# Early loading of the first edge lines, a separate turn count for restaging gather indices, and a new order of vector work in the put and final loops

A Trainium2 kernel in raw Bass, reviewed for correctness before it was run.

## The reference

~~~python
import numpy as np
import jax
import jax.numpy as jnp
def _softmax(x, axis=-1):
    return jax.nn.softmax(x, axis=axis)
def _gelu(x):
    return jax.nn.gelu(x, approximate=True)
def _silu(x):
    return jax.nn.silu(x)
def _sigmoid(x):
    return jax.nn.sigmoid(x)
def _layernorm(x, axis=-1, eps=1e-05):
    m = jnp.mean(x, axis=axis, keepdims=True)
    v = jnp.var(x, axis=axis, keepdims=True)
    return (x - m) / jnp.sqrt(v + eps)
def _scatter_add(tgt, idx, src, axis=0):
    return tgt.at[idx].add(src)
def _segment_sum(src, seg, n):
    return jax.ops.segment_sum(src, seg, n)
kernel_name = 'mk_gnn_resnorm_d2_gnn_r32_44449a'
def setup_inputs(seed: int=0):
    np.random.seed(seed)
    _w = jnp.asarray
    def _rec_inputs():
        import jax
        import jax.numpy as jnp
        _gk = jax.random.key(seed)
        x = -0.0001006 + 1 * jax.random.normal(jax.random.fold_in(_gk, 1), (50000, 96), jnp.float32)
        src = jax.random.randint(jax.random.fold_in(_gk, 2), (25000,), 0, 50000, jnp.int32)
        dst = jax.random.randint(jax.random.fold_in(_gk, 3), (25000,), 0, 50000, jnp.int32)
        _o = jnp.argsort(dst, stable=True)
        src = src[_o]
        dst = dst[_o]
        edge_attr_32 = 0.000196303 + 1.00016 * jax.random.normal(jax.random.fold_in(_gk, 12), (25000, 32), jnp.float32)
        return (x, src, dst, edge_attr_32)
    x, src, dst, edge_attr_32 = _rec_inputs()
    def _L0_gnn_setup():
        import jax, jax.numpy as jnp
        import numpy as np
        N, E = (50000, 25000)
        DIN = DOUT = 96
        DE = 32
        def _egnn_conv(x, src, dst, edge_attr, W_msg, W_edge, W_root, b):
            msg = x[src] @ W_msg + edge_attr @ W_edge
            agg = jax.ops.segment_max(msg, dst, num_segments=x.shape[0])
            agg = jnp.where(jnp.isneginf(agg), 0.0, agg)
            return agg + x @ W_root + b
        key = jax.random.key(seed)
        ks = jax.random.split(key, 10)
        rn = lambda k, sh, sc: jax.random.normal(k, sh, jnp.float32) * sc
        return {'X': rn(ks[0], (N, DIN), 1.0), 'edge_index': jax.random.randint(ks[1], (2, E), 0, N, jnp.int32), 'edge_attr': rn(ks[2], (E, DE), 1.0), 'W1_msg': rn(ks[3], (DIN, DOUT), DIN ** (-0.5)), 'W1_edge': rn(ks[4], (DE, DOUT), DE ** (-0.5)), 'W1_root': rn(ks[5], (DIN, DOUT), DIN ** (-0.5)), 'b1': jnp.zeros((DOUT,), jnp.float32), 'W2_msg': rn(ks[6], (DOUT, DOUT), DOUT ** (-0.5)), 'W2_edge': rn(ks[7], (DE, DOUT), DE ** (-0.5)), 'W2_root': rn(ks[8], (DOUT, DOUT), DOUT ** (-0.5)), 'b2': jnp.zeros((DOUT,), jnp.float32)}
    _L0_gnn_all = _L0_gnn_setup()
    _L0_gnn_in = {k: v for k, v in _L0_gnn_all.items() if k in ('W1_msg', 'W1_edge', 'W1_root', 'b1', 'W2_msg', 'W2_edge', 'W2_root', 'b2')}
    del _L0_gnn_all
    def _L1_gnn_setup():
        import jax, jax.numpy as jnp
        import numpy as np
        N_NODES = 50000
        N_EDGES = 25000
        D_MODEL = 96
        HEADS = 4
        key = jax.random.key(seed)
        ks = jax.random.split(key, 6)
        scale = 1.0 / np.sqrt(D_MODEL)
        return {'embeds': jax.random.normal(ks[0], (N_NODES, D_MODEL), dtype=jnp.float32), 'qW': jax.random.normal(ks[1], (D_MODEL, D_MODEL), dtype=jnp.float32) * scale, 'kW': jax.random.normal(ks[2], (D_MODEL, D_MODEL), dtype=jnp.float32) * scale, 'vW': jax.random.normal(ks[3], (D_MODEL, D_MODEL), dtype=jnp.float32) * scale, 'rows': jax.random.randint(ks[4], (N_EDGES,), 0, N_NODES, dtype=jnp.int32), 'cols': jax.random.randint(ks[5], (N_EDGES,), 0, N_NODES, dtype=jnp.int32)}
    _L1_gnn_all = _L1_gnn_setup()
    _L1_gnn_in = {k: v for k, v in _L1_gnn_all.items() if k in ('qW', 'kW', 'vW')}
    del _L1_gnn_all
    return {'x': x, 'src': src, 'dst': dst, 'edge_attr_32': edge_attr_32, 'L0_gnn_W1_msg': _L0_gnn_in['W1_msg'], 'L0_gnn_W1_edge': _L0_gnn_in['W1_edge'], 'L0_gnn_W1_root': _L0_gnn_in['W1_root'], 'L0_gnn_b1': _L0_gnn_in['b1'], 'L0_gnn_W2_msg': _L0_gnn_in['W2_msg'], 'L0_gnn_W2_edge': _L0_gnn_in['W2_edge'], 'L0_gnn_W2_root': _L0_gnn_in['W2_root'], 'L0_gnn_b2': _L0_gnn_in['b2'], 'L1_gnn_qW': _L1_gnn_in['qW'], 'L1_gnn_kW': _L1_gnn_in['kW'], 'L1_gnn_vW': _L1_gnn_in['vW']}
def reference(x, src, dst, edge_attr_32, L0_gnn_W1_msg, L0_gnn_W1_edge, L0_gnn_W1_root, L0_gnn_b1, L0_gnn_W2_msg, L0_gnn_W2_edge, L0_gnn_W2_root, L0_gnn_b2, L1_gnn_qW, L1_gnn_kW, L1_gnn_vW):
    import jax
    import jax.numpy as jnp
    def _L0_gnn_ref(X, edge_index, edge_attr, W1_msg, W1_edge, W1_root, b1, W2_msg, W2_edge, W2_root, b2):
        import jax, jax.numpy as jnp
        import numpy as np
        N, E = (50000, 25000)
        DIN = DOUT = 96
        DE = 32
        def _egnn_conv(x, src, dst, edge_attr, W_msg, W_edge, W_root, b):
            msg = x[src] @ W_msg + edge_attr @ W_edge
            agg = jax.ops.segment_max(msg, dst, num_segments=x.shape[0])
            agg = jnp.where(jnp.isneginf(agg), 0.0, agg)
            return agg + x @ W_root + b
        src, dst = (edge_index[0], edge_index[1])
        c1 = jax.nn.leaky_relu(_egnn_conv(X, src, dst, edge_attr, W1_msg, W1_edge, W1_root, b1))
        c2 = jax.nn.leaky_relu(_egnn_conv(c1, src, dst, edge_attr, W2_msg, W2_edge, W2_root, b2))
        return c2
    def _L1_gnn_ref(embeds, qW, kW, vW, rows, cols):
        import jax, jax.numpy as jnp
        import numpy as np
        N_NODES = 50000
        N_EDGES = 25000
        D_MODEL = 96
        HEADS = 4
        nvar, d = embeds.shape
        dh = d // HEADS
        e = rows.shape[0]
        q = (embeds[rows] @ qW).reshape(e, HEADS, dh)
        k = (embeds[cols] @ kW).reshape(e, HEADS, dh)
        v = (embeds[cols] @ vW).reshape(e, HEADS, dh)
        scores = jnp.clip(jnp.einsum('ehd,ehd->eh', q, k), -10.0, 10.0)
        exp_s = jnp.exp(scores)
        norms = jax.ops.segment_sum(exp_s, rows, num_segments=nvar)[rows]
        w = exp_s / (norms + 1e-08)
        res = jax.ops.segment_sum(w[:, :, None] * v, rows, num_segments=nvar).reshape(nvar, d)
        return embeds + res
    edge_index = jnp.stack([src, dst])
    x = _layernorm(x + _L0_gnn_ref(x, edge_index, edge_attr_32, L0_gnn_W1_msg, L0_gnn_W1_edge, L0_gnn_W1_root, L0_gnn_b1, L0_gnn_W2_msg, L0_gnn_W2_edge, L0_gnn_W2_root, L0_gnn_b2), axis=-1)
    x = _layernorm(x + _L1_gnn_ref(x, L1_gnn_qW, L1_gnn_kW, L1_gnn_vW, src, dst), axis=-1)
    return x
_drawn_inputs = setup_inputs
def setup_inputs(seed=0):
    import zlib
    import numpy as np
    out = dict(_drawn_inputs(seed))
    spreads = {'L0_gnn_b1': (0.0, 0.1), 'L0_gnn_b2': (0.0, 0.1)}
    factors = {}
    for name, (base, spread) in spreads.items():
        noise = np.random.default_rng([zlib.crc32(name.encode()), seed]).standard_normal(out[name].shape)
        drawn = base * np.exp(spread * noise) if base else spread * noise
        out[name] = jnp.asarray(drawn.astype(out[name].dtype))
    for name, factor in factors.items():
        out[name] = (out[name] * factor).astype(out[name].dtype)
    return out
~~~

## The kernel before

This version passed the check below.

Parts that the change does not touch are left out, as marked.

~~~python
import concourse.bass as bass
from concourse import mybir
from contextlib import ExitStack
F32 = mybir.dt.float32
I32 = mybir.dt.int32
ALU = mybir.AluOpType
ACT = mybir.ActivationFunctionType
AX = mybir.AxisListType
class Step:
    def __init__(self, eng, turn, k, kept, last):
        self.eng, self.turn, self.k, self.kept, self.last = eng, turn, k, kept, last
        self.u = k % 2
    def back(self, n):
        return Step(self.eng, self.turn, self.k - n, self.kept, self.last)
    def exists(self):
        return not isinstance(self.turn, int) or 0 <= 2 * self.turn + self.k < self.last
    def of_turn(self, mult, plus):
        if isinstance(self.turn, int):
            return self.turn * mult + plus
        if (mult, plus) not in self.kept:
            self.kept[mult, plus] = self.eng.snap(self.turn * mult + plus)
        return self.kept[mult, plus]
    def value(self, mult, plus):
        return self.of_turn(2 * mult, self.k * mult + plus)
    def at(self, plus):
        return self.value(1, plus)
    def uses(self, plus, each):
        return self.of_turn(each, (self.k // 2 + plus) * each)
def wait(eng, s, value):
    if isinstance(value, int) and value <= 0:
        return
    eng.wait_ge(s, value)
def pipeline(eng, groups, lag, body):
    first = (lag + 3) // 2
    for g in range(2 * first):
        body(Step(eng, g // 2, g % 2, {}, groups))
    with eng.Fori(first, groups // 2) as t:
        kept = {}
        for k in range(2):
            body(Step(eng, t, k, kept, groups))
    for g in range(groups, groups + lag):
        body(Step(eng, g // 2, g % 2, {}, groups))
def gnn_program(nc, x, x_columns, edge_attr, src_tiles, dst_tiles, dst_next_tiles, src_line, dst_line,
                w_msg, w_edge, w_root, bias, w_q, w_k, w_v, out):
    N, D = x.shape
    E, DE = edge_attr.shape
    P = 125
    TILES = E // P
    TG = 4
    GROUPS = TILES // TG
    GE = TG * P
    ROWS = N // (GROUPS * P)
    HALF = ROWS // 2
    BLOCK = P * ROWS
    LAST_ROWS = 20
    LAST_BLOCK = P * LAST_ROWS
    LAST_BLOCKS = N // LAST_BLOCK
    HEADS = 4
    DH = D // HEADS
    DV = D + HEADS
    SLOTS = 2 * TG
    SPARE = SLOTS * P
    SPLIT = 80
    SLOPE = 0.01
    EPS = 1e-5
    NORM_EPS = 1e-8
    CLIP = 10.0
    NEG = -3.0e38
    STEP = 3.0e33
# ... lines 70 to 72 left out
    y1_table = nc.dram_tensor("y1_table", (N + SPARE, D), F32, kind="Internal").ap()
    z2x_table = nc.dram_tensor("z2x_table", (N + SPARE, 2 * D), F32, kind="Internal").ap()
    z2_rows = z2x_table.rearrange("n (two d) -> (n two) d", two=2)
    x1_table = nc.dram_tensor("x1_table", (N, D), F32, kind="Internal").ap()
    sum_table = nc.dram_tensor("sum_table", (N + SPARE, DV), F32, kind="Internal").ap()
    ctx = ExitStack()
    with ctx:
        def sb(name, shape, dt=F32):
            return ctx.enter_context(nc.sbuf_tensor(name, shape, dt))
        def sem(name):
            return ctx.enter_context(nc.semaphore(name))
        def pair(name):
            return [sem(f"{name}_{u}") for u in range(2)]
        bank = [ctx.enter_context(nc.psum_tensor(f"bank{i}", [128, 512], F32)) for i in range(8)]
# ... lines 87 to 170 left out
        last_squares = carve(LAST_ROWS)
        last_mean2 = carve(2, LAST_ROWS)
        last_var = carve(2, LAST_ROWS)
        last_std = carve(2, LAST_ROWS)
        last_rstd = carve(2, LAST_ROWS)
        last_shift = carve(2, LAST_ROWS)
        loaded = sem("loaded")
        zero_set = sem("zero_set")
# ... lines 179 to 181 left out
        attr_in = sem("attr_in")
        consts_made = sem("consts_made")
        index_steps = sem("index_steps")
        puts_made = sem("puts_made")
        means_made = sem("means_made")
        centered = sem("centered")
        sp_turns = sem("sp_turns")
        pool_turns = sem("pool_turns")
        class Layer:
            def __init__(self, n):
                self.n = n
                self.idx_staged = sem(f"layer{n}_idx_staged")
                self.nodes_leaky = sem(f"layer{n}_nodes_leaky")
                self.rows_kept = sem(f"layer{n}_rows_kept")
                self.restaged = sem(f"layer{n}_restaged")
                self.feat_done = sem(f"layer{n}_feat_done")
                self.featT_made = sem(f"layer{n}_featT_made")
                self.dst_scaled = sem(f"layer{n}_dst_scaled")
                self.cut_made = sem(f"layer{n}_cut_made")
                self.msg_done = sem(f"layer{n}_msg_done")
                self.max_done = sem(f"layer{n}_max_done")
                self.back_done = sem(f"layer{n}_back_done")
                self.put_staged = sem(f"layer{n}_put_staged")
                self.nodeT_done = pair(f"layer{n}_nodeT_done")
                self.nodeT_made = pair(f"layer{n}_nodeT_made")
                self.root_done = pair(f"layer{n}_root_done")
                self.y_made = pair(f"layer{n}_y_made")
                self.gathered = pair(f"layer{n}_gathered")
                self.dst_in = pair(f"layer{n}_dst_in")
                self.nodes_in = pair(f"layer{n}_nodes_in")
                self.y_stored = pair(f"layer{n}_y_stored")
                self.put_done = pair(f"layer{n}_put_done")
        class Attention:
            def __init__(self):
# ... lines 216 to 249 left out
        class LastLoop:
            def __init__(self):
# ... lines 252 to 264 left out
                self.stored = pair("last_stored")
        layers = [Layer(0), Layer(1)]
        att = Attention()
        last = LastLoop()
        sames_counted = sem("sames_counted")
        sames_in = pair("sames_in")
        NODE_DMAS = 32
        GATHERED = 16 * TG
        BOTH_GATHERED = 2 * GATHERED
        ALL_PUT = GATHERED * GROUPS // 2
        ALL_NODES = NODE_DMAS * GROUPS // 2
        LOADS = 14
        def node_parts(table, row, rows=ROWS, columns=slice(None)):
            v = table[bass.ds(row, P * rows), columns].rearrange("(p r) d -> p r d", r=rows)
            return [(v[a:b], a, b) for a, b in ((0, SPLIT), (SPLIT, P))]
        block = ctx.enter_context(nc.Block())
        @block.sync
        def _(sp):
            loads = [(wqkv[:, 0:D], w_q), (wqkv[:, D:2 * D], w_k), (wqkv[:, 2 * D:3 * D], w_v),
                     (src_i[:, 0:TILES], src_tiles), (dst_i[:, 0:TILES], dst_tiles), (next_i[:, :], dst_next_tiles)]
            for n in range(2):
                loads += [(wcat[n][0:D, :], w_msg[n]), (wcat[n][D:D + DE, :], w_edge[n]), (wroot[n][:, :], w_root[n]),
                          (bias_b[n][:, :], bias[n][None, :].to_broadcast([P, D]))]
            assert len(loads) == LOADS
            for to, of in loads[3:6] + loads[0:3] + loads[6:]:
                sp.dma_start(to, of).then_inc(loaded, 16)
            sp.wait_ge(zero_set, 1)
            for table, width in ((y1_table, D), (z2x_table[:, 0:D], D), (sum_table, DV)):
                sp.dma_start(table[N:N + SPARE, :].rearrange("(p r) d -> p r d", r=SLOTS),
                             zeros[:, :, 0:width]).then_inc(spares_zeroed, 16)
            for L in layers:
                n = L.n
                def take(s, L=L, n=n):
                    if s.exists():
                        node, u = s.value(BLOCK, 0), s.u
                        if n == 0:
                            wait(sp, L.root_done[1], s.at(-1))
                            sp.sem_inc(sp_turns, 1)
                            sp.dma_start(x_cols[:, u, :], x_columns[:, bass.ds(node, BLOCK)]).then_inc(L.nodes_in[u], 16)
                            sp.dma_start(kept_rows[:, bass.ds(s.value(TG, 0), TG), D:D + DE],
                                         edge_attr[bass.ds(s.value(GE, 0), GE), :].rearrange("(j p) d -> p j d", p=P)
                                         ).then_inc(attr_in, 16)
                        else:
                            wait(sp, L.nodeT_done[1], s.at(-1))
                            for v, lo, hi in node_parts(y1_table, node):
                                sp.dma_start(node_in[lo:hi, u], v).then_inc(L.nodes_in[u], 16)
                    b = s.back(2)
                    if b.exists():
                        node = b.value(BLOCK, 0)
                        wait(sp, L.y_made[1], b.at(1))
                        for v, lo, hi in node_parts(y1_table if n == 0 else z2x_table, node, columns=slice(0, D)):
                            sp.dma_start(v, y_out[lo:hi, b.u]).then_inc(L.y_stored[b.u], 16)
                if n == 1:
                    for u in range(2):
                        sp.wait_ge(layers[0].put_done[u], ALL_PUT)
                pipeline(sp, GROUPS, 2, take)
                def put_loads(s, L=L, n=n):
                    edge, node = s.value(GE, 0), s.value(BLOCK, 0)
                    wait(sp, L.dst_scaled, s.at(-1))
                    sp.sem_inc(sp_turns, 1)
                    sp.dma_start(dst_row[:, s.u, :], dst_line[bass.ds(edge, GE + 1)][None, :].to_broadcast([D, GE + 1])
                                 ).then_inc(L.dst_in[s.u], 16)
                    if n == 0:
                        wait(sp, sames_counted, s.at(-1))
                        sp.sem_inc(sp_turns, 1)
                        sp.dma_start(src_row[:, s.u, :], src_line[bass.ds(edge, GE)][None, :].to_broadcast([128, GE])
                                     ).then_inc(sames_in[s.u], 16)
                        sp.dma_start(z2x_table[bass.ds(node, BLOCK), D:2 * D],
                                     x[bass.ds(node, BLOCK), :]).then_inc(x_copied, 16)
                    else:
                        for v, lo, hi in node_parts(sum_table, node):
                            sp.dma_start(v, zeros[lo:hi]).then_inc(sums_zeroed, 16)
                pipeline(sp, GROUPS, 0, put_loads)
            for u in range(2):
                sp.wait_ge(layers[1].put_done[u], ALL_PUT)
            sp.wait_ge(x_copied, 16 * GROUPS)
            sp.wait_ge(sames_counted, GROUPS)
            def attend(s):
                if s.exists():
                    node, edge = s.value(BLOCK, 0), s.value(GE, 0)
                    wait(sp, att.nodes_made, s.at(-1))
                    for v, lo, hi in node_parts(z2x_table, node):
                        sp.dma_start(nodes_zx[lo:hi, s.u], v).then_inc(att.nodes_in[s.u], 16)
                    wait(sp, att.same_made, s.at(-1))
                    sp.sem_inc(sp_turns, 1)
                    sp.dma_start(src_row[:, s.u, :], src_line[bass.ds(edge, GE)][None, :].to_broadcast([128, GE])
                                 ).then_inc(att.src_in[s.u], 16)
                b = s.back(3)
                if b.exists():
                    node = b.value(BLOCK, 0)
                    wait(sp, att.x1_made, b.at(1))
                    for v, lo, hi in node_parts(x1_table, node):
                        sp.dma_start(v, y_out[lo:hi, b.u]).then_inc(att.x1_stored[b.u], 16)
            pipeline(sp, GROUPS, 3, attend)
# ... lines 359 to 379 left out
        def _(pool):
            nc.gpsimd.memset(zeros[:], 0.0).then_inc(zero_set, 1)
            nc.gpsimd.memset(ident[:], 0.0).then_inc(consts_made, 1)
            nc.gpsimd.memset(earlier[:], 1.0).then_inc(consts_made, 1)
            nc.gpsimd.memset(src_i[:, TILES:], 0)
            nc.gpsimd.memset(dst_i[:, TILES:], 0)
# ... lines 386 to 389 left out
            nc.gpsimd.memset(mean_of[:], 1.0 / D).then_inc(consts_made, 1)
            pool.wait_ge(consts_made, 4)
            nc.gpsimd.affine_select(out=ident[:], in_=ident[:], compare_op=ALU.not_equal, fill=1.0, base=0,
                                    pattern=[[-1, 128]], channel_multiplier=1).then_inc(consts_made, 1)
            nc.gpsimd.affine_select(out=earlier[:], in_=earlier[:], compare_op=ALU.is_gt, fill=0.0, base=0,
                                    pattern=[[P, TG], [-1, GE]], channel_multiplier=1).then_inc(consts_made, 1)
            def scatter(s, table, rows, done):
                for j in range(TG):
                    at = s.u * TG + j
                    pool.indirect_dma_start(
                        out=table, in_=rows[:, s.u, j, :], in_offset=None,
                        out_offset=bass.IndirectOffsetOnAxis(ap=put_idx[:, at:at + 1], axis=0),
                        compute_op=ALU.add).then_inc(done[s.u], 16)
            for L in layers:
                if L.n == 1:
                    for u in range(2):
                        pool.wait_ge(layers[0].put_done[u], ALL_PUT)
                def take(s, L=L, table=(x, y1_table)[L.n]):
                    wait(pool, L.rows_kept, s.at(-1))
                    wait(pool, L.idx_staged, s.at(1))
                    pool.sem_inc(pool_turns, 1)
                    for j in range(TG):
                        at = s.u * TG + j
                        pool.indirect_dma_start(
                            out=gath[:, s.u, j, 0:D], out_offset=None, in_=table[0:N, :],
                            in_offset=bass.IndirectOffsetOnAxis(ap=take_src[:, at:at + 1], axis=0),
                        ).then_inc(L.gathered[s.u], 16)
                pipeline(pool, GROUPS, 0, take)
                for u in range(2):
                    pool.wait_ge(L.y_stored[u], ALL_NODES)
                pool.wait_ge(spares_zeroed, 16 * 3)
                def put_rows_in(s, L=L, table=(y1_table, z2_rows)[L.n]):
                    wait(pool, L.put_staged, s.at(1))
                    pool.sem_inc(pool_turns, 1)
                    scatter(s, table, put_rows, L.put_done)
                pipeline(pool, GROUPS, 0, put_rows_in)
            for u in range(2):
                pool.wait_ge(layers[1].put_done[u], ALL_PUT)
            pool.wait_ge(x_copied, 16 * GROUPS)
            pool.wait_ge(sums_zeroed, NODE_DMAS * GROUPS)
            def attend(s):
                if s.exists():
                    wait(pool, att.ends_made, s.at(-1))
                    wait(pool, att.idx_staged, s.at(1))
                    pool.sem_inc(pool_turns, 1)
                    for j in range(2 * TG):
                        idx = take_src if j < TG else take_dst
                        at = s.u * TG + j % TG
                        pool.indirect_dma_start(
                            out=ends[:, s.u, j, :], out_offset=None, in_=z2x_table[0:N, :],
                            in_offset=bass.IndirectOffsetOnAxis(ap=idx[:, at:at + 1], axis=0),
                        ).then_inc(att.gathered[s.u], 16)
                b = s.back(3)
                if b.exists():
                    before = b.back(1)
                    if before.exists():
                        wait(pool, att.put_done[before.u], before.uses(1, GATHERED))
                    wait(pool, att.sums_staged, b.at(1))
                    pool.sem_inc(pool_turns, 1)
                    scatter(b, sum_table, sums, att.put_done)
            pipeline(pool, GROUPS, 3, attend)
            pool.wait_ge(att.x1_made, GROUPS)
            def finish(s):
                wait(pool, last.inv_made, s.at(1))
                sums_by_head = last_sums[:, s.u, :, 0:D].rearrange("p r (h d) -> p r h d", d=DH)
                nc.gpsimd.tensor_tensor(sums_by_head, sums_by_head,
                                        inv_den[:, s.u].rearrange("p (r h) -> p r h", h=HEADS)[:, :, :, None].to_broadcast([P, LAST_ROWS, HEADS, DH]),
                                        ALU.mult).then_inc(last.res_made, 1)
            pipeline(pool, LAST_BLOCKS, 0, finish)
        @block.scalar
        def _(act):
            act.wait_ge(loaded, 16 * LOADS)
            act.wait_ge(consts_made, 6)
            def copy_indices(s, plus, into, of):
                return nc.scalar.copy(into[:, s.u * TG:(s.u + 1) * TG], of[:, bass.ds(s.value(TG, plus * TG), TG)])
            def first_indices(pairs, done):
                for u in range(2):
                    for into, of in pairs:
                        copied = nc.scalar.copy(into[:, u * TG:(u + 1) * TG], of[:, u * TG:(u + 1) * TG])
                    copied.then_inc(done, 1)
            for L in layers:
                n = L.n
                if n == 1:
                    act.wait_ge(layers[0].rows_kept, GROUPS)
                first_indices([(take_src, src_i)], L.idx_staged)
                def take(s, L=L, n=n):
                    wait(act, L.rows_kept, s.at(1))
                    copy_indices(s, 2, take_src, src_i).then_inc(L.idx_staged, 1)
                    if n == 1:
                        for h in range(2):
                            wait(act, L.nodeT_done[h], s.at(1))
                            wait(act, L.root_done[h], s.at(0))
                            nc.scalar.copy(nodeT[:, h, :], bank[4 + h][0:D, 0:HALF * P]).then_inc(L.nodeT_made[h], 1)
                pipeline(act, GROUPS, 0, take)
                act.wait_ge(puts_made, n + 1)
                def put_steps(s, L=L, n=n):
                    if s.exists():
                        wait(act, L.dst_in[s.u], s.uses(1, 16))
                        wait(act, L.cut_made, s.at(-1))
                        nc.scalar.activation(dst_scaled[:, s.u, :], dst_row[:, s.u, :], ACT.Copy,
                                             scale=STEP).then_inc(L.dst_scaled, 1)
                        wait(act, L.feat_done, s.at(1))
                        wait(act, L.msg_done, s.at(-1))
                        nc.scalar.copy(featT[:, s.u, :], bank[s.u][:, 0:GE]).then_inc(L.featT_made, 1)
                    b = s.back(2)
                    if b.exists():
                        wait(act, L.back_done, b.at(1))
                        wait(act, L.put_done[b.u], b.uses(0, GATHERED))
                        copy_indices(b, 0, put_idx, put[n])
                        nc.scalar.copy(put_rows[:, b.u].rearrange("p j d -> p (j d)"),
# ... lines 500 to 502 left out
            for u in range(2):
                act.wait_ge(layers[1].put_done[u], ALL_PUT)
            first_indices([(take_src, src_i), (take_dst, dst_i)], att.idx_staged)
            def attend(s):
# ... lines 507 to 511 left out
                if b2.exists():
                    wait(act, att.sums_done, b2.at(1))
                    wait(act, att.put_done[b2.u], b2.uses(0, GATHERED))
                    copy_indices(b2, 0, put_idx, put[2])
                    nc.scalar.copy(sums[:, b2.u].rearrange("p j d -> p (j d)"),
# ... lines 517 to 532 left out
                if b1.exists():
                    wait(act, att.shift_made, b1.at(1))
                    wait(act, att.x1_stored[b1.u], b1.uses(0, NODE_DMAS))
                    for r in range(ROWS):
                        e = 2 * TG + r
# ... lines 538 to 540 left out
                if s.exists():
                    wait(act, att.var_made, s.at(1))
                    nc.scalar.activation(std[:, s.u, :], var[:, s.u, :], ACT.Sqrt,
                                         bias=eps[0:P, 0:1]).then_inc(att.std_made, 1)
            pipeline(act, GROUPS, 2, attend)
            def finish(s):
                u = s.u
                wait(act, last.var_made, s.at(1))
                nc.scalar.activation(last_std[:, u, :], last_var[:, u, :], ACT.Sqrt,
                                     bias=eps[0:P, 0:1]).then_inc(last.std_made, 1)
                wait(act, last.shift_made, s.at(1))
                wait(act, last.stored[u], s.uses(0, NODE_DMAS))
                for r in range(LAST_ROWS):
                    made = nc.scalar.activation(last_out[:, u, r, :], last_pre[:, u, r, :], ACT.Identity,
# ... lines 555 to 558 left out
        def _(dve):
# ... lines 560 to 584 left out
            for L in layers:
                n = L.n
                def take(s, L=L, n=n):
                    if s.exists():
                        wait(dve, L.gathered[s.u], s.uses(1, GATHERED))
                        kept = kept_rows[:, bass.ds(s.value(TG, 0), TG), 0:D]
                        if n == 0:
                            nc.vector.tensor_copy(kept, gath[:, s.u, :, 0:D]).then_inc(L.rows_kept, 1)
                        else:
                            nc.vector.scalar_tensor_tensor(kept, gath[:, s.u, :, 0:D], SLOPE, gath[:, s.u, :, 0:D],
                                                           ALU.mult, ALU.max).then_inc(L.rows_kept, 1)
                            wait(dve, L.nodes_in[s.u], s.uses(1, NODE_DMAS))
                            nc.vector.scalar_tensor_tensor(node_in[:, s.u], node_in[:, s.u], SLOPE, node_in[:, s.u],
                                                           ALU.mult, ALU.max).then_inc(L.nodes_leaky, 1)
                    b = s.back(n)
                    if b.exists():
                        for h in range(2):
                            wait(dve, L.root_done[h], b.at(1))
                            if h == 0:
                                wait(dve, L.y_stored[b.u], b.uses(0, NODE_DMAS))
                            nc.vector.tensor_tensor(y_out[:, b.u, h * HALF:(h + 1) * HALF, :],
                                                    bank[6 + h][0:P, 0:HALF * D].rearrange("p (r d) -> p r d", d=D),
                                                    bias_b[n][:, None, :].to_broadcast([P, HALF, D]),
                                                    ALU.add).then_inc(L.y_made[h], 1)
                if n == 1:
                    dve.wait_ge(layers[0].feat_done, GROUPS)
                pipeline(dve, GROUPS, n, take)
                if n == 0:
                    dve.wait_ge(attr_in, 16 * GROUPS)
                def put_steps(s, L=L, n=n):
                    if s.exists():
                        wait(dve, L.feat_done, s.at(-1))
                        wait(dve, L.rows_kept, s.at(1))
                        nc.vector.tensor_copy(gath[:, s.u], kept_rows[:, bass.ds(s.value(TG, 0), TG), :]).then_inc(L.restaged, 1)
                        if n == 0:
                            wait(dve, sames_in[s.u], s.uses(1, 16))
                            wait(dve, sames_counted, s.at(0))
                            for j in range(TG):
                                k = s.value(TG, j)
                                counted = nc.vector.scalar_tensor_tensor(
                                    same[:, j, :], src_row[0:P, s.u, :], src_f[:, bass.ds(k, 1)], earlier[:, j, :],
                                    ALU.is_equal, ALU.mult, accum_out=earlier_count[:, bass.ds(k, 1)])
                            counted.then_inc(sames_counted, 1)
                    b = s.back(1)
                    if b.exists():
                        wait(dve, L.dst_scaled, b.at(1))
                        wait(dve, L.max_done, b.at(-1))
                        nc.vector.tensor_tensor(cut[:, b.u, :], dst_scaled[:, b.u, 0:GE], dst_scaled[:, b.u, 1:GE + 1],
                                                ALU.subtract).then_inc(L.cut_made, 1)
                        wait(dve, L.msg_done, b.at(1))
                        wait(dve, L.back_done, b.at(-1))
                        wait(dve, L.cut_made, b.at(1))
                        wait(dve, L.max_done, b.at(0))
                        nc.vector.tensor_tensor_scan(msg_max[:, b.u, :], cut[:, b.u, :], bank[2][0:D, 0:GE],
                                                     msg_max[:, 1 - b.u, GE - 1:GE], ALU.add, ALU.max).then_inc(L.max_done, 1)
                if n == 1:
                    dve.wait_ge(layers[0].back_done, GROUPS)
                link(nc.vector.memset(msg_max[:, 1, GE - 1:GE], NEG))
                pipeline(dve, GROUPS, 1, put_steps)
            dve.wait_ge(sames_counted, GROUPS)
            link(nc.vector.tensor_scalar(earlier_count[:], earlier_count[:], 0.0, None, ALU.is_equal))
            link(nc.vector.tensor_copy(put_f[:], src_f[:]))
            to_put(2, earlier_count[:])
            def measure(rows, into, at, n, done):
                for r in range(n):
                    measured = nc.vector.bn_stats(into[:, at + r, :], rows[:, r, :])
                measured.then_inc(done, 1)
            def variance(s, sems, m, near, square, twice_mean, into):
# ... lines 653 to 656 left out
                dve.wait_ge(sems[1], s.at(1))
                nc.vector.scalar_tensor_tensor(near, near, 0.25, near, ALU.mult, ALU.mult).then_inc(sems[2], 1)
                dve.wait_ge(sems[2], s.at(1))
                nc.vector.scalar_tensor_tensor(into, square, 1.0 / D, near, ALU.mult, ALU.add).then_inc(sems[3], 1)
            def attend(s):
                b = s.back(1)
                if s.exists():
                    u = s.u
                    wait(dve, att.gathered[u], s.uses(1, BOTH_GATHERED))
                    wait(dve, att.endsT_done, s.at(-1))
                    nc.vector.scalar_tensor_tensor(ends_pre[:, u], ends[:, u, :, 0:D], SLOPE, ends[:, u, :, 0:D],
                                                   ALU.mult, ALU.max).then_inc(att.ends_leaky, 1)
                    wait(dve, att.ends_leaky, s.at(1))
                    nc.vector.tensor_tensor(ends_pre[:, u], ends_pre[:, u], ends[:, u, :, D:2 * D],
# ... lines 671 to 673 left out
                if b.exists():
# ... lines 675 to 685 left out
                    nc.vector.tensor_tensor(scores[:], scores[:], both_rstd[:, b.u, :, None].to_broadcast([P, TG, HEADS]),
                                            ALU.mult).then_inc(att.scaled_made, 1)
                    dve.wait_ge(att.scaled_made, b.at(1))
                    wait(dve, att.exp_made, b.at(0))
                    nc.vector.tensor_scalar(clipped[:], scores[:], -CLIP, CLIP, ALU.max, ALU.min).then_inc(att.clip_made, 1)
                if s.exists():
                    wait(dve, att.nodes_in[s.u], s.uses(1, NODE_DMAS))
                    wait(dve, att.x1_made, s.at(-1))
                    nc.vector.scalar_tensor_tensor(nodes_pre[:, s.u], nodes_zx[:, s.u, :, 0:D], SLOPE, nodes_zx[:, s.u, :, 0:D],
                                                   ALU.mult, ALU.max).then_inc(att.nodes_leaky, 1)
                    wait(dve, att.nodes_leaky, s.at(1))
                    nc.vector.tensor_tensor(nodes_pre[:, s.u], nodes_pre[:, s.u], nodes_zx[:, s.u, :, D:2 * D],
# ... lines 698 to 702 left out
                if b.exists():
                    wait(dve, att.src_in[b.u], b.uses(1, 16))
                    wait(dve, att.sums_done, b.at(0))
                    for j in range(TG):
# ... lines 707 to 710 left out
                    nc.vector.tensor_tensor(weight_rstd[:], vals[:, b.u, :, D:DV],
                                            rstd[:, b.u, TG:2 * TG, None].to_broadcast([P, TG, HEADS]),
                                            ALU.mult).then_inc(att.weight_made, 1)
                    dve.wait_ge(att.weight_made, b.at(1))
                    for j in range(TG):
                        v = bank[3 + 2 * b.u + j // 2][0:P, (j % 2) * 2 * D + D:(j % 2 + 1) * 2 * D]
                        made = nc.vector.tensor_tensor(
                            vals[:, b.u, j, 0:D].rearrange("p (h d) -> p h d", d=DH),
                            v.rearrange("p (h d) -> p h d", d=DH),
                            weight_rstd[:, j, :, None].to_broadcast([P, HEADS, DH]), ALU.mult)
                    made.then_inc(att.val_made, 1)
                if s.exists():
                    wait(dve, att.std_made, s.at(1))
                    nc.vector.reciprocal(rstd[:, s.u, :], std[:, s.u, :]).then_inc(att.rstd_made, 1)
                    dve.wait_ge(att.rstd_made, s.at(1))
                    nc.vector.tensor_tensor(both_rstd[:, s.u, :], rstd[:, s.u, 0:TG], rstd[:, s.u, TG:2 * TG],
                                            ALU.mult).then_inc(att.ends_scaled, 1)
                    nc.vector.scalar_tensor_tensor(shift[:, s.u, :], mean2[:, s.u, 2 * TG:], -0.5, rstd[:, s.u, 2 * TG:],
                                                   ALU.mult, ALU.mult).then_inc(att.shift_made, 1)
            for u in range(2):
                dve.wait_ge(layers[1].put_done[u], ALL_PUT)
            pipeline(dve, GROUPS, 1, attend)
            for u in range(2):
                dve.wait_ge(att.put_done[u], ALL_PUT)
            dve.wait_ge(att.x1_made, GROUPS)
            def finish(s):
                b = s.back(1)
                if s.exists():
                    wait(dve, last.blocks_in[s.u], s.uses(1, 2 * NODE_DMAS))
                    wait(dve, last.inv_made, s.at(0))
                    nc.vector.tensor_scalar(den[:], last_sums[:, s.u, :, D:DV], NORM_EPS, None, ALU.add).then_inc(last.den_made, 1)
                    dve.wait_ge(last.den_made, s.at(1))
                    wait(dve, last.res_made, s.at(-1))
                    nc.vector.reciprocal(inv_den[:, s.u], den[:].rearrange("p r h -> p (r h)")
                                         ).then_inc(last.inv_made, 1)
                if b.exists():
                    dve.wait_ge(last.pre_made, b.at(1))
                    measure(last_pre[:, b.u], last_moments[:, b.u], 0, LAST_ROWS, last.measured)
                    variance(b, (last.measured, last.halves_added, last.spread_made, last.var_made),
                             last_moments[:, b.u], last_apart, last_squares, last_mean2[:, b.u, :], last_var[:, b.u, :])
                if s.exists():
                    wait(dve, last.res_made, s.at(1))
                    wait(dve, last.out_made, s.at(-1))
                    nc.vector.scalar_tensor_tensor(last_pre[:, s.u], last_x1[:, s.u], 2.0, last_sums[:, s.u, :, 0:D],
                                                   ALU.mult, ALU.add).then_inc(last.pre_made, 1)
                if b.exists():
                    wait(dve, last.std_made, b.at(1))
                    nc.vector.reciprocal(last_rstd[:, b.u, :], last_std[:, b.u, :]).then_inc(last.rstd_made, 1)
                    dve.wait_ge(last.rstd_made, b.at(1))
                    nc.vector.scalar_tensor_tensor(last_shift[:, b.u, :], last_mean2[:, b.u, :], -0.5, last_rstd[:, b.u, :],
                                                   ALU.mult, ALU.mult).then_inc(last.shift_made, 1)
            pipeline(dve, LAST_BLOCKS, 1, finish)
        @block.tensor
        def _(pe):
            pe.wait_ge(loaded, 16 * LOADS)
            pe.wait_ge(consts_made, 6)
            nc.tensor.matmul(bank[0][0:D, 0:3 * D], mean_of[:], wqkv[:], start=True, stop=True).then_inc(means_made, 1)
            for L in layers:
                n = L.n
                def take(s, L=L, n=n):
                    if n == 0:
                        wait(pe, L.nodes_in[s.u], s.uses(1, 16))
                        columns = x_cols[:, s.u, :].rearrange("d (p r) -> d r p", r=ROWS)
                    else:
# ... lines 775 to 813 left out
                pipeline(pe, GROUPS, 2, put_steps)
            pe.wait_ge(layers[1].put_staged, GROUPS)
            def attend(s):
                b = s.back(1)
# ... lines 818 to 843 left out
def kernel(x, src, dst, edge_attr_32, L0_gnn_W1_msg, L0_gnn_W1_edge, L0_gnn_W1_root, L0_gnn_b1,
# ... lines 845 to 862 left out
    ap = {k: nc.dram_tensor(k, v.shape, mybir.dt.from_np(v.dtype), kind="ExternalInput").ap() for k, v in arrays.items()}
    out = nc.dram_tensor("out", arrays["x"].shape, F32, kind="ExternalOutput").ap()
# ... lines 865 to 870 left out
~~~

## The change

The change shortens waits between the phases of the two message-passing layers and the last normalisation. The sync engine loads the first two groups' destination and source lines before the node pipeline. The scalar engine restages gather indices as soon as the Pool queue has moved on to its next turn, without waiting for the gathered rows to be consumed. On the vector engine, duplicate counting moves behind the running maximum, and the final reciprocal and shift come before the next block's residual sum.

~~~diff
--- before.py
+++ after.py
@@ -11,8 +11,10 @@
         self.eng, self.turn, self.k, self.kept, self.last = eng, turn, k, kept, last
         self.u = k % 2
     def back(self, n):
         return Step(self.eng, self.turn, self.k - n, self.kept, self.last)
+    def was_loaded_ahead(self):
+        return isinstance(self.turn, int) and 2 * self.turn + self.k < 2
     def exists(self):
         return not isinstance(self.turn, int) or 0 <= 2 * self.turn + self.k < self.last
     def of_turn(self, mult, plus):
         if isinstance(self.turn, int):
@@ -190,8 +192,9 @@
         class Layer:
             def __init__(self, n):
                 self.n = n
                 self.idx_staged = sem(f"layer{n}_idx_staged")
+                self.take_turns = sem(f"layer{n}_take_turns")
                 self.nodes_leaky = sem(f"layer{n}_nodes_leaky")
                 self.rows_kept = sem(f"layer{n}_rows_kept")
                 self.restaged = sem(f"layer{n}_restaged")
                 self.feat_done = sem(f"layer{n}_feat_done")
@@ -291,8 +294,19 @@
             sp.wait_ge(zero_set, 1)
             for table, width in ((y1_table, D), (z2x_table[:, 0:D], D), (sum_table, DV)):
                 sp.dma_start(table[N:N + SPARE, :].rearrange("(p r) d -> p r d", r=SLOTS),
                              zeros[:, :, 0:width]).then_inc(spares_zeroed, 16)
+            def load_lines(s, L, n):
+                edge = s.value(GE, 0)
+                wait(sp, L.dst_scaled, s.at(-1))
+                sp.sem_inc(sp_turns, 1)
+                sp.dma_start(dst_row[:, s.u, :], dst_line[bass.ds(edge, GE + 1)][None, :].to_broadcast([D, GE + 1])
+                             ).then_inc(L.dst_in[s.u], 16)
+                if n == 0:
+                    wait(sp, sames_counted, s.at(-1))
+                    sp.sem_inc(sp_turns, 1)
+                    sp.dma_start(src_row[:, s.u, :], src_line[bass.ds(edge, GE)][None, :].to_broadcast([128, GE])
+                                 ).then_inc(sames_in[s.u], 16)
             for L in layers:
                 n = L.n
                 def take(s, L=L, n=n):
                     if s.exists():
@@ -316,20 +330,17 @@
                             sp.dma_start(v, y_out[lo:hi, b.u]).then_inc(L.y_stored[b.u], 16)
                 if n == 1:
                     for u in range(2):
                         sp.wait_ge(layers[0].put_done[u], ALL_PUT)
+                    sp.wait_ge(layers[0].dst_scaled, GROUPS)
+                for u in range(2):
+                    load_lines(Step(sp, 0, u, {}, GROUPS), L, n)
                 pipeline(sp, GROUPS, 2, take)
                 def put_loads(s, L=L, n=n):
-                    edge, node = s.value(GE, 0), s.value(BLOCK, 0)
-                    wait(sp, L.dst_scaled, s.at(-1))
-                    sp.sem_inc(sp_turns, 1)
-                    sp.dma_start(dst_row[:, s.u, :], dst_line[bass.ds(edge, GE + 1)][None, :].to_broadcast([D, GE + 1])
-                                 ).then_inc(L.dst_in[s.u], 16)
+                    if not s.was_loaded_ahead():
+                        load_lines(s, L, n)
+                    node = s.value(BLOCK, 0)
                     if n == 0:
-                        wait(sp, sames_counted, s.at(-1))
-                        sp.sem_inc(sp_turns, 1)
-                        sp.dma_start(src_row[:, s.u, :], src_line[bass.ds(edge, GE)][None, :].to_broadcast([128, GE])
-                                     ).then_inc(sames_in[s.u], 16)
                         sp.dma_start(z2x_table[bass.ds(node, BLOCK), D:2 * D],
                                      x[bass.ds(node, BLOCK), :]).then_inc(x_copied, 16)
                     else:
                         for v, lo, hi in node_parts(sum_table, node):
@@ -406,16 +417,17 @@
                         pool.wait_ge(layers[0].put_done[u], ALL_PUT)
                 def take(s, L=L, table=(x, y1_table)[L.n]):
                     wait(pool, L.rows_kept, s.at(-1))
                     wait(pool, L.idx_staged, s.at(1))
-                    pool.sem_inc(pool_turns, 1)
+                    pool.sem_inc(L.take_turns, 1)
                     for j in range(TG):
                         at = s.u * TG + j
                         pool.indirect_dma_start(
                             out=gath[:, s.u, j, 0:D], out_offset=None, in_=table[0:N, :],
                             in_offset=bass.IndirectOffsetOnAxis(ap=take_src[:, at:at + 1], axis=0),
                         ).then_inc(L.gathered[s.u], 16)
                 pipeline(pool, GROUPS, 0, take)
+                pool.sem_inc(L.take_turns, 1)
                 for u in range(2):
                     pool.wait_ge(L.y_stored[u], ALL_NODES)
                 pool.wait_ge(spares_zeroed, 16 * 3)
                 def put_rows_in(s, L=L, table=(y1_table, z2_rows)[L.n]):
@@ -472,9 +484,9 @@
                 if n == 1:
                     act.wait_ge(layers[0].rows_kept, GROUPS)
                 first_indices([(take_src, src_i)], L.idx_staged)
                 def take(s, L=L, n=n):
-                    wait(act, L.rows_kept, s.at(1))
+                    wait(act, L.take_turns, s.at(2))
                     copy_indices(s, 2, take_src, src_i).then_inc(L.idx_staged, 1)
                     if n == 1:
                         for h in range(2):
                             wait(act, L.nodeT_done[h], s.at(1))
@@ -615,17 +627,8 @@
                     if s.exists():
                         wait(dve, L.feat_done, s.at(-1))
                         wait(dve, L.rows_kept, s.at(1))
                         nc.vector.tensor_copy(gath[:, s.u], kept_rows[:, bass.ds(s.value(TG, 0), TG), :]).then_inc(L.restaged, 1)
-                        if n == 0:
-                            wait(dve, sames_in[s.u], s.uses(1, 16))
-                            wait(dve, sames_counted, s.at(0))
-                            for j in range(TG):
-                                k = s.value(TG, j)
-                                counted = nc.vector.scalar_tensor_tensor(
-                                    same[:, j, :], src_row[0:P, s.u, :], src_f[:, bass.ds(k, 1)], earlier[:, j, :],
-                                    ALU.is_equal, ALU.mult, accum_out=earlier_count[:, bass.ds(k, 1)])
-                            counted.then_inc(sames_counted, 1)
                     b = s.back(1)
                     if b.exists():
                         wait(dve, L.dst_scaled, b.at(1))
                         wait(dve, L.max_done, b.at(-1))
@@ -636,8 +639,17 @@
                         wait(dve, L.cut_made, b.at(1))
                         wait(dve, L.max_done, b.at(0))
                         nc.vector.tensor_tensor_scan(msg_max[:, b.u, :], cut[:, b.u, :], bank[2][0:D, 0:GE],
                                                      msg_max[:, 1 - b.u, GE - 1:GE], ALU.add, ALU.max).then_inc(L.max_done, 1)
+                        if n == 0:
+                            wait(dve, sames_in[b.u], b.uses(1, 16))
+                            wait(dve, sames_counted, b.at(0))
+                            for j in range(TG):
+                                k = b.value(TG, j)
+                                counted = nc.vector.scalar_tensor_tensor(
+                                    same[:, j, :], src_row[0:P, b.u, :], src_f[:, bass.ds(k, 1)], earlier[:, j, :],
+                                    ALU.is_equal, ALU.mult, accum_out=earlier_count[:, bass.ds(k, 1)])
+                            counted.then_inc(sames_counted, 1)
                 if n == 1:
                     dve.wait_ge(layers[0].back_done, GROUPS)
                 link(nc.vector.memset(msg_max[:, 1, GE - 1:GE], NEG))
                 pipeline(dve, GROUPS, 1, put_steps)
@@ -747,19 +759,18 @@
                     dve.wait_ge(last.pre_made, b.at(1))
                     measure(last_pre[:, b.u], last_moments[:, b.u], 0, LAST_ROWS, last.measured)
                     variance(b, (last.measured, last.halves_added, last.spread_made, last.var_made),
                              last_moments[:, b.u], last_apart, last_squares, last_mean2[:, b.u, :], last_var[:, b.u, :])
-                if s.exists():
-                    wait(dve, last.res_made, s.at(1))
-                    wait(dve, last.out_made, s.at(-1))
-                    nc.vector.scalar_tensor_tensor(last_pre[:, s.u], last_x1[:, s.u], 2.0, last_sums[:, s.u, :, 0:D],
-                                                   ALU.mult, ALU.add).then_inc(last.pre_made, 1)
-                if b.exists():
                     wait(dve, last.std_made, b.at(1))
                     nc.vector.reciprocal(last_rstd[:, b.u, :], last_std[:, b.u, :]).then_inc(last.rstd_made, 1)
                     dve.wait_ge(last.rstd_made, b.at(1))
                     nc.vector.scalar_tensor_tensor(last_shift[:, b.u, :], last_mean2[:, b.u, :], -0.5, last_rstd[:, b.u, :],
                                                    ALU.mult, ALU.mult).then_inc(last.shift_made, 1)
+                if s.exists():
+                    wait(dve, last.res_made, s.at(1))
+                    wait(dve, last.out_made, s.at(-1))
+                    nc.vector.scalar_tensor_tensor(last_pre[:, s.u], last_x1[:, s.u], 2.0, last_sums[:, s.u, :, 0:D],
+                                                   ALU.mult, ALU.add).then_inc(last.pre_made, 1)
             pipeline(dve, LAST_BLOCKS, 1, finish)
         @block.tensor
         def _(pe):
             pe.wait_ge(loaded, 16 * LOADS)
~~~

## The check

The check is the build for the chip, then a run in the instruction-level simulator with its race detector on. The run must end, and the outputs must be finite and agree with the reference within bounds. The ways it can end:

A. it passes
B. a data race: two accesses to the same memory (SBUF, PSUM or DRAM) that nothing orders, a PSUM bank conflict among them
C. a semaphore race: a wait that different increments can meet, or an increment or clear that is not ordered with a wait and can change what the wait sees
D. deadlock or hang: instructions wait on each other for ever, whether the build finds the cycle, the simulator stops, or the run times out
E. NaN or inf turns up in an output or on the way
F. wrong values: finite, but they differ from the reference by more than the check allows
G. a read of memory that was never written or still holds another tile's data, or an access out of bounds
H. the build refuses the kernel: no space, an operand or instruction that the hardware rules do not allow, or a check of the builder such as low-precision accumulation
I. the chip stops the program with an error

## The review, before the run

**Least trusted: `take_src`, two slots.**
- ACT writes slot `u` for group g+2 in `copy_indices(s, 2, take_src, src_i)`. The four indirect DMAs of group g read that slot through `IndirectOffsetOnAxis(ap=take_src[:, at:at + 1], axis=0)`.
- The old guard was `wait(act, L.rows_kept, s.at(1))`. `rows_kept` reaches g+1 only after DVE has waited for all 64 increments of `gathered` for group g, so those gathers had completed.
- The new guard is `wait(act, L.take_turns, s.at(2))`. Its value g+2 comes from `pool.sem_inc(L.take_turns, 1)` at the start of Pool turn g+1.
- With g=0, turn 1 waits for `rows_kept >= 0`, which is no wait, and `idx_staged >= 2`, which `first_indices` has already supplied. Pool can therefore raise `take_turns` to 2 just after issuing group 0's gathers. ACT may then overwrite slot 0 while nothing has waited on `gathered[0]`.
- In steady state, turn g+1 waits for `rows_kept >= g`, which covers groups through g-1 and never group g.
- After the loop, the extra `sem_inc` follows group 49's gathers with no wait at all.
- The Trainium skill's PSUM page says a sequencer-only increment may fire once earlier instructions are dispatched, and is not a completion signal. The gathers' only completion signal is `.then_inc(L.gathered[s.u], 16)`, and the new path does not pass through it.
- The order holds only if the detector counts the index read as finished when Pool issues the DMA. No line establishes that. The kernel elsewhere guards even same-engine reuse by completion, for example `wait(dve, last.inv_made, s.at(0))` before rewriting `den`.

**Counts of `take_turns`.** Pool gives 50 increments plus one, 51 per layer. ACT's last wait, g=49, is 51. `idx_staged` is 2 after `first_indices` and g+3 after step g, and Pool needs g+1. There is no cycle, and one engine increments the semaphore in order.

**`dst_row`, `src_row` loaded ahead.**
- `pipeline(sp, GROUPS, 0, put_loads)` peels exactly groups 0 and 1, the ones `was_loaded_ahead` skips, so each group loads once.
- Group 2 reuses slot 0 after `dst_scaled >= 1` and `sames_counted >= 1`.
- Layer 1 waits for `layers[0].dst_scaled` to reach 50 before overwriting.
- ACT may now write `dst_scaled` for group 0 earlier. Its layer 0 `back_done` waits already follow the old cuts.
- The allocations are not all visible, so aliasing with take-phase buffers is a small residual risk.

**Duplicate counting on `b`.**
- With lag 1, b runs 0 to 49, giving 50 increments.
- At the drain step, g=50: turn 25, k=-1, slot 1, `uses(1, 16)` = 400, which is right for group 49.
- SP's load for group g waits for `sames_counted >= g-1`. That comes from DVE step g-1, which needs lines only through g-2. There is no deadlock.
- `same` is guarded by `b.at(0)`.
- The loop snaps a couple more values, for example -4 to -1 on `value(TG, j)`; a register shortage looks unlikely.

**Final loop.**
- `last_shift` and `last_rstd` for b are now written before this step's `out_made` wait. The previous step waited for `out_made >= b-1`, so group b-2 in the same slot is already read.
- `last_pre` still waits for `out_made >= s-1`.
- ACT computes `last_std` straight after `var_made`, so the earlier `std_made` wait closes no cycle.

**Other orders.**
- `gath` reuse still has `wait(pool, L.rows_kept, s.at(-1))`.
- Layer 1's `first_indices` waits for all 50 of layer 0's `rows_kept`.
- Attention waits for all layer 1 puts.
- PSUM use, shapes, dtypes and arithmetic are unchanged.

A: 0.38, B: 0.48, C: 0.03, D: 0.03, E: 0.01, F: 0.03, G: 0.01, H: 0.02, I: 0.01.

Forecast: B.

## The result

The version failed with a data race.

~~~text
RaceCondition: Single-core race (core 0)
WRITE(take_src) without proper synchronization with prior op READ(take_src) that updates layer0_gathered_0 to 16, but this WRITE only waited on layer0_gathered_0 >= 0.
Prior Instruction I-682 :  PL DMACopy out=[dt.float32@gath_set:[[1024, 125], [1, 96]]] in=[dt.float32@x_set:[[96, 50000], [1, 96]], dt.int32@take_src_set:[[8, 125], [1, 1]], R[Pool_last_index_680]] queue=qPoolDynamic mode=Copy oob_is_err=True cce_op=AluOpType.bypass single_packet=False ant_dge_precooked=False  update:S[layer0_gathered_0]+=16
Current Instruction I-1359 : ACT TensorCopy wait:S[layer0_take_turns]>=2 out=[dt.int32@take_src_set:[[8, 125], [1, 4]]] in=[dt.int32@src_i_set+8:[[208, 125], [1, 4]]]  update:S[layer0_idx_staged]++1
~~~

## The repair

A later version passed the same check. Against the failing version:

~~~diff
--- before.py
+++ after.py
@@ -187,19 +187,18 @@
         puts_made = sem("puts_made")
         means_made = sem("means_made")
         centered = sem("centered")
         sp_turns = sem("sp_turns")
         pool_turns = sem("pool_turns")
         class Layer:
             def __init__(self, n):
                 self.n = n
                 self.idx_staged = sem(f"layer{n}_idx_staged")
-                self.take_turns = sem(f"layer{n}_take_turns")
                 self.nodes_leaky = sem(f"layer{n}_nodes_leaky")
                 self.rows_kept = sem(f"layer{n}_rows_kept")
                 self.restaged = sem(f"layer{n}_restaged")
                 self.feat_done = sem(f"layer{n}_feat_done")
                 self.featT_made = sem(f"layer{n}_featT_made")
                 self.dst_scaled = sem(f"layer{n}_dst_scaled")
                 self.cut_made = sem(f"layer{n}_cut_made")
                 self.msg_done = sem(f"layer{n}_msg_done")
                 self.max_done = sem(f"layer{n}_max_done")
@@ -412,27 +411,26 @@
                         out_offset=bass.IndirectOffsetOnAxis(ap=put_idx[:, at:at + 1], axis=0),
                         compute_op=ALU.add).then_inc(done[s.u], 16)
             for L in layers:
                 if L.n == 1:
                     for u in range(2):
                         pool.wait_ge(layers[0].put_done[u], ALL_PUT)
                 def take(s, L=L, table=(x, y1_table)[L.n]):
                     wait(pool, L.rows_kept, s.at(-1))
                     wait(pool, L.idx_staged, s.at(1))
-                    pool.sem_inc(L.take_turns, 1)
+                    pool.sem_inc(pool_turns, 1)
                     for j in range(TG):
                         at = s.u * TG + j
                         pool.indirect_dma_start(
                             out=gath[:, s.u, j, 0:D], out_offset=None, in_=table[0:N, :],
                             in_offset=bass.IndirectOffsetOnAxis(ap=take_src[:, at:at + 1], axis=0),
                         ).then_inc(L.gathered[s.u], 16)
                 pipeline(pool, GROUPS, 0, take)
-                pool.sem_inc(L.take_turns, 1)
                 for u in range(2):
                     pool.wait_ge(L.y_stored[u], ALL_NODES)
                 pool.wait_ge(spares_zeroed, 16 * 3)
                 def put_rows_in(s, L=L, table=(y1_table, z2_rows)[L.n]):
                     wait(pool, L.put_staged, s.at(1))
                     pool.sem_inc(pool_turns, 1)
                     scatter(s, table, put_rows, L.put_done)
                 pipeline(pool, GROUPS, 0, put_rows_in)
             for u in range(2):
@@ -479,19 +477,19 @@
                     for into, of in pairs:
                         copied = nc.scalar.copy(into[:, u * TG:(u + 1) * TG], of[:, u * TG:(u + 1) * TG])
                     copied.then_inc(done, 1)
             for L in layers:
                 n = L.n
                 if n == 1:
                     act.wait_ge(layers[0].rows_kept, GROUPS)
                 first_indices([(take_src, src_i)], L.idx_staged)
                 def take(s, L=L, n=n):
-                    wait(act, L.take_turns, s.at(2))
+                    wait(act, L.gathered[s.u], s.uses(1, GATHERED))
                     copy_indices(s, 2, take_src, src_i).then_inc(L.idx_staged, 1)
                     if n == 1:
                         for h in range(2):
                             wait(act, L.nodeT_done[h], s.at(1))
                             wait(act, L.root_done[h], s.at(0))
                             nc.scalar.copy(nodeT[:, h, :], bank[4 + h][0:D, 0:HALF * P]).then_inc(L.nodeT_made[h], 1)
                 pipeline(act, GROUPS, 0, take)
                 act.wait_ge(puts_made, n + 1)
                 def put_steps(s, L=L, n=n):
~~~

## Which parts matter

Each of these was run through the same check:

- only the part of the repair at lines 421 to 421 (from `pool.sem_inc(L.take_turns, 1)`) of the failing version: deadlocked ("DeadlockException: Deadlock detected! / simulate(): machine quiescent with 39 timeline(s) still parked — deadlock: /   core 0 I-1359: parked on SemWait { wait: SyncWait { sync_type: semaphore, id: 114, ant_name: Some("layer0_take_turns"), wait_mode: sem_ge_imm, wait_value: Some(2), wait_reg: None }, receive_overhead_ns: 8 }")
- only the part of the repair at lines 429 to 429 (from `pool.sem_inc(L.take_turns, 1)`) of the failing version: failed with a data race, as before
- only the part of the repair at lines 488 to 488 (from `wait(act, L.take_turns, s.at(2))`) of the failing version: passed the check

## Why

**The fault.** `take_src` has two slots of four index columns. Pool's gathers read a slot through `IndirectOffsetOnAxis(ap=take_src[:, at:at + 1], axis=0)`, and ACT refills it two groups later with `copy_indices(s, 2, take_src, src_i)`. The failing version guards the refill with `wait(act, L.take_turns, s.at(2))`. That semaphore is raised by `pool.sem_inc(L.take_turns, 1)`, which stands before a turn's gathers, and once after the loop, and shows only that Pool has moved past issuing the previous turn's.

**The message, counted out.** The write waits for `layer0_take_turns >= 2`, which is `s.at(2)` for group 0. It reads `src_i_set+8`, column 2·TG = 8, so it carries group 2's indices, and its output is the first slot of `take_src`. The read is the gather that raises `layer0_gathered_0` from 0 to 16. That is group 0, j = 0 of layer 0, reading the same slot.

Pool's order is: increment to 1, issue group 0's four gathers, begin turn 1, increment to 2. Turn 1 waits for `rows_kept >= 0`, which `wait` drops, and for `idx_staged >= 2`, which `first_indices` supplies. Nothing on this path waits for a gather, so the tool finds that the write "only waited on layer0_gathered_0 >= 0".

The earlier guard, `wait(act, L.rows_kept, s.at(1))`, was sound. DVE raises `rows_kept` for a group only after waiting for that group's full `gathered` count.

**The repair.** Line 488 alone passed the check. It replaces the guard with `wait(act, L.gathered[s.u], s.uses(1, GATHERED))`, which is 64 for group 0 and 128 for group 2: four gathers of 16 for each use of the slot.

No other increments can meet that wait. Pool's gathers for group g+2 need `idx_staged >= g+3`, and ACT gives that increment only after this wait. So the full count means that this group's four gathers are done. This cures the fault, because the slot's readers have completed before it is rewritten. It still takes DVE's copy out of the chain, as the failing version wanted.

**Lines that do not cure it.**
- Line 421 alone deadlocked. In code order, Pool's take loop comes first and the increment at line 429 comes after the loop. With line 421 changed, no turn raises `take_turns`. ACT parks at its first step, waiting for 2, as the message shows for I-1359. By the code, Pool's step for group 2 needs `idx_staged >= 3`, and that third increment stands behind ACT's wait. Line 429 is never reached, and its one increment would not have been enough.
- Line 429 alone failed with the race as before. It removes the extra increment that only ACT's last step needs.
- With line 488 in place, nothing waits on `take_turns`, so the changes at lines 421 and 429 and the removal of the semaphore's declaration are clean-up.

**The rest of the change.** The early line loads, the moved duplicate count and the new order in the final loop stay in the passing run with line 488 alone. They have nothing to do with the failure.

**Not settled.** The tool reports one pair. By the code, the other gathers of the group, later groups and layer 1 stand the same way, but no run shows each of them. Whether ACT's copy would actually land before the indices are read is not shown either.

## On a chip

It could do harm: if ACT's copy lands before the Q7 cores have read the offsets, group 0 gathers group 2's rows, and the messages are silently wrong. This rests on the Trainium skill's PSUM page, where a sequencer increment can fire while earlier work is still in flight, and on its DMA page, where the Q7 cores build such descriptors in software. How wide the window is on a chip is not run.

## The review in hindsight

The review was right, and it named the very pair of accesses that the tool reported. The deciding step was to ask what the new semaphore proves. It traced group 0 and found that Pool can "raise `take_turns` to 2 just after issuing group 0's gathers" while "nothing has waited on `gathered[0]`", then compared this with the old path through `rows_kept`.

It kept 0.38 on a pass, and the doubt it states is that "The order holds only if the detector counts the index read as finished when Pool issues the DMA". The message closes that doubt: the detector ties the read of `take_src` to the gather's own completion increment. The doubt was fair before a run; the example set against it, a VectorE wait before `den` is rewritten, says little about a DMA's offset operand.

Its remark on snapped values holds as a net count. `value(TG, j)` brings in -4 to -1 while 5 to 7 fall away (4 is still used for `kept_rows`), and `uses(1, 16)` on `b` needs one value more, so the loop keeps two more.

## What to carry to other kernels

When a guard on a reused buffer is changed, ask what the new semaphore proves: that the reader was issued, or that it has completed. The offset column of an indirect DMA is an operand like any other: the checker does not count its read as finished when the DMA is issued, and a wait for the DMA's own completion increment ends it. A sequencer increment on the issuing queue that stands after the DMA, with no wait that covers the DMA and no drain between them, does not give that order, while a wait for the full count of every DMA on the slot can; check as well that no other DMA's increments can meet that count.
